# A change to a kernel

A Trainium2 kernel in raw Bass. Each change is traced through the code before it is run; then its result is given, and at the end why.

## The inputs

From the reference program:

~~~python
kernel_name = 'mk_perceiver_d2_seqx_r2_0c2e60'
~~~

The reference program's inputs, by name, type and shape:

~~~text
x: float32 [4, 128, 512]
ctx_1024: float32 [4, 2048, 512]
L0_xattn_Wq: float32 [512, 512]
L0_xattn_bq: float32 [512]
L0_xattn_Wk: float32 [512, 512]
L0_xattn_bk: float32 [512]
L0_xattn_Wv: float32 [512, 512]
L0_xattn_bv: float32 [512]
L0_xattn_Wo: float32 [512, 512]
L0_xattn_bo: float32 [512]
L0_attn_W_in: float32 [2320, 512]
L0_attn_conv_w: float32 [1280, 4]
L0_attn_conv_b: float32 [1280]
L0_attn_dt_bias: float32 [16]
L0_attn_A_log: float32 [16]
L0_attn_D_param: float32 [16]
L0_attn_norm_w: float32 [1024]
L0_attn_W_out: float32 [512, 1024]
L0_ffn_gate_w: float32 [8, 512]
L0_ffn_gate_b: float32 [8]
L0_ffn_expert_bias: float32 [8]
L0_ffn_w1: float32 [8, 512, 2048]
L0_ffn_b1: float32 [8, 2048]
L0_ffn_w2: float32 [8, 2048, 512]
L0_ffn_b2: float32 [8, 512]
L1_xattn_w_q: float32 [512, 512]
L1_xattn_b_q: float32 [512]
L1_xattn_w_kv: float32 [512, 1024]
L1_xattn_b_kv: float32 [1024]
L1_xattn_w_out: float32 [512, 512]
L1_xattn_b_out: float32 [512]
L1_attn_Wq: float32 [512, 512]
L1_attn_bq: float32 [512]
L1_attn_Wk: float32 [512, 512]
L1_attn_bk: float32 [512]
L1_attn_Wv: float32 [512, 512]
L1_attn_bv: float32 [512]
L1_attn_Wo: float32 [512, 512]
L1_attn_bo: float32 [512]
L1_ffn_gate_w: float32 [8, 512]
L1_ffn_w_gate: float32 [8, 256, 512]
L1_ffn_w_up: float32 [8, 256, 512]
L1_ffn_w_down: float32 [8, 512, 256]
~~~

## The kernel

This version passes the check below. Parts that the changes do not touch are left out, as marked.

~~~python
from contextlib import ExitStack
import math
import concourse.bass as bass
from concourse import mybir
F32 = mybir.dt.float32
ALU = mybir.AluOpType
ACT = mybir.ActivationFunctionType
AX = mybir.AxisListType
P = 128
B = 4
T = B * P
D = 512
KD = D // P
Z = 2048
ZB = 512
NZB = Z // ZB
ZC = Z // P
H = 16
DK = D // H
G = H // 4
DI = 1024
# ... lines 22 to 25 left out
E = 8
# ... lines 27 to 32 left out
COL = {}
_n = 0
for _name, _w in (("bq0", 4), ("bk0", 4), ("bq1", 4), ("bk1", 4), ("bv1x", 4), ("bq2", 4), ("bk2", 4),
                  ("conv_w", CB * TAPS), ("conv_b", CB), ("b1", E * FF // P),
                  ("gate0", KD * E), ("gate1", KD * E)):
    COL[_name] = (_n, _n + _w)
    _n += _w
# ... lines 40 to 46 stand in the diff
    _n += _w
NROW = _n
class Tiles:
    def __init__(self, sems, plan, banks=8):
        self.ready, self.read = sems[0], {"act": sems[1], "dve": sems[2]}
        self.banks = banks
        self.number, self.reader, self.count = {}, {}, {}
# ... lines 54 to 60 left out
    def bank(self, key):
        return self.number[key] % self.banks
# ... lines 63 to 67 left out
    def wait_ready(self, eng, key):
        eng.wait_ge(self.ready, self.number[key] + 1)
    def wait_read(self, eng, key):
        eng.wait_ge(self.read[self.reader[key]], self.count[key])
    def signal(self, key):
        return self.read[self.reader[key]]
def build(nc, a, out):
    ctx = ExitStack()
    with ctx:
        def sb(name, shape):
# ... lines 78 to 88 stand in the diff
        causal = sb("causal", [P, 4, P])
        ones8 = sb("ones8", [E, P])
        ramp8 = sb("ramp8", [P, E])
        stats = sb("stats", [P, B, 6])
        mv = sb("mv", [P, B, 2])
        small = sb("small", [P, 8, B])
        gat = sb("gat", [P, 6, B * E])
# ... lines 96 to 111 stand in the diff
            v = arena[0:dt_p, at * 512:at * 512 + n]
            if len(shape) == 2:
                v = v.rearrange("p (a b) -> p a b", a=shape[0])
# ... lines 115 to 134 stand in the diff
        sig = part(56, 4, D)
        dtx = part(0, B, DI)
        xD = part(9, B, DI)
        seg = part(27, 4, 4 * P)
        decay = part(31, 4, 4 * P)
        GT = part(35, B, P)
# ... lines 141 to 147 stand in the diff
        hT = [part(8 * NW + 4 * n, 4, T) for n in range(2)]
        b2 = part(8 * NW + 8, D, dt_p=E)
        onehotT = part(8 * NW + 9, T, dt_p=E)
# ... lines 151 to 168 left out
        ps = ctx.enter_context(nc.psum_tensor("ps", [P, 8, 512], F32))
        def col(name, i=0):
            return cols[:, COL[name][0] + i:COL[name][0] + i + 1]
        def row(name):
            return rows[:, ROW[name][0]:ROW[name][1]]
        consts_made = sem("consts_made")
        consts_loaded = sem("consts_loaded")
        x_loaded = sem("x_loaded")
        w0_loaded = sem("w0_loaded")
# ... lines 178 to 180 left out
        rstd_guess = [sem(f"rstd_guess{n}") for n in range(6)]
        xn_ready = [sem(f"xn_ready{n}") for n in range(6)]
# ... lines 183 to 205 stand in the diff
        conv_acc = sem("conv_acc")
        conv_ready = sem("conv_ready")
# ... lines 208 to 249 left out
        tiles1 = Tiles(s1, plan1)
# ... lines 251 to 265 left out
        tiles2 = Tiles(s2, plan2)
# ... lines 267 to 283 left out
        QSCALE = 1.0 / math.sqrt(DK)
# ... lines 285 to 287 left out
        def _(sp):
            def wait_in_loop(semaphore, value):
                sp.wait_ge(semaphore, value)
# ... lines 291 to 311 stand in the diff
            with sp.Fori(0, E) as e:
                for q in range(4):
# ... lines 314 to 318 left out
            sp.wait_ge(quarter_done, 4 * E + NW)
            sp.wait_ge(y_added, E + 1)
            sp.dma_start(ctx_head, a["ctx_head"]).then_inc(wDE_loaded, 16)
# ... lines 322 to 325 left out
            sp.wait_ge(tiles3.ready, tiles3.number[("o4", B - 1)] + 1)
# ... lines 327 to 332 left out
            sp.wait_ge(y_added, E + 1 + B)
            sp.dma_start(out.rearrange("b p d -> p b d"), X[:]).then_inc(stored, 16)
            sp.wait_ge(stored, 16)
        @block.gpsimd
        def _(pool):
            pool.memset(ident[:], 0.0).then_inc(consts_made, 1)
            pool.memset(upper[:], 1.0).then_inc(consts_made, 1)
# ... lines 340 to 348 stand in the diff
                               base=0, pattern=[[1, P]], channel_multiplier=-1).then_inc(consts_made, 1)
            pool.affine_select(out=later[:], in_=later[:], compare_op=ALU.is_gt, fill=0.0,
                               base=0, pattern=[[-1, P]], channel_multiplier=1).then_inc(consts_made, 1)
# ... lines 352 to 359 stand in the diff
        def _(act):
            steps = [0]
            def step(ins):
                steps[0] += 1
                ins.then_inc(act_step, 1)
                act.wait_ge(act_step, steps[0])
            def rstd_start(n):
                act.wait_ge(var_ready[n], 1)
                step(act.activation(small[:, 1], small[:, 0], ACT.Ln))
                act.activation(small[:, 1], small[:, 1], ACT.Exp, scale=-0.5).then_inc(rstd_guess[n], 1)
            def turn_read(tiles, st, dst):
                for b in range(B):
                    tiles.wait_ready(act, (st, "turn", b))
                    act.activation(dst[:, :, b * P:(b + 1) * P],
# ... lines 374 to 406 stand in the diff
            act.wait_ge(pad_zero, 1)
            preb = pre.rearrange("p m (b t) -> p m b t", b=B)
            for m in range(CB):
                tiles2.wait_ready(act, ("xbc", m))
                act.activation(preb[:, m, :, TAPS - 1:], ps[:, tiles2.bank(("xbc", m))].rearrange("p (b t) -> p b t", b=B),
                               ACT.Copy).then_inc(tiles2.read["act"], 1)
            act.wait_ge(dt_in, 1)
            act.activation(dts[:, 2], dts[:, 1], ACT.Exp, scale=-1.0).then_inc(dt_step_act, 1)
            act.wait_ge(dt_in, 2)
            act.activation(dts[:, 4], dts[:, 3], ACT.Ln).then_inc(dt_step_act, 1)
            act.activation(rinv[:, 0], row("a_log"), ACT.Exp).then_inc(dt_step_act, 1)
# ... lines 418 to 457 left out
            with act.Fori(0, E) as e:
                for q in range(4):
                    act.wait_ge(quarter_done, e * 4 + q - 1 + NW)
                    for m in range(4):
                        act.wait_ge(h_tile, e * 16 + q * 4 + m + 1)
                        act.activation(hT[q % 2][:, m], ps[:, m % 2], ACT.Relu,
                                       bias=cols[:, bass.ds(e * 16 + (COL["b1"][0] + 4 * q + m), 1)])\
                           .then_inc(h_written, 1)
            def small_attention(st, norm, kbias, wait_w):
                rstd_start(norm)
                turn_read(tiles3, "n" + st, xnT)
                for m in range(G):
                    tiles3.wait_ready(act, ("k" + st, m))
                    act.activation(kT[:, m], ps[:, tiles3.bank(("k" + st, m))], ACT.Identity,
                                   bias=col(kbias, m)).then_inc(tiles3.read["act"], 1)
# ... lines 473 to 504 left out
            tiles3.wait_ready(act, "choiceT")
            act.activation(choiceT[:], ps[0:E, tiles3.bank("choiceT")], ACT.Copy).then_inc(tiles3.read["act"], 1)
# ... lines 507 to 513 left out
        def _(dve):
            steps = [0]
# ... lines 516 to 527 left out
            def layernorm(n):
# ... lines 529 to 537 left out
                for b in range(B):
                    dve.tensor_scalar(xn[:, b], X[:, b], mv[:, b, 0:1], small[:, 1, b:b + 1],
                                      ALU.subtract, ALU.mult).then_inc(xn_ready[n], 1)
            def add_output(tiles, st, bias=None):
# ... lines 542 to 545 left out
                for b in range(B):
                    tiles.wait_ready(dve, (st, b))
# ... lines 548 to 605 stand in the diff
                tiles2.wait_ready(dve, ("dt", b))
                dve.tensor_tensor(dts[:, 0, b * H:(b + 1) * H], ps[:, tiles2.bank(("dt", b)), 0:H],
                                  row("dt_bias"), ALU.add).then_inc(tiles2.read["dve"], 1)
            tiles2.wait_read(dve, ("dt", B - 1))
            step(dve.tensor_scalar(dts[:, 8], dts[:, 0], -1.0, None, ALU.mult))
            dve.tensor_tensor(dts[:, 1], dts[:, 0], dts[:, 8], ALU.max).then_inc(dt_in, 1)
            dve.wait_ge(dt_step_act, 1)
            dve.tensor_scalar(dts[:, 3], dts[:, 2], 1.0, None, ALU.add).then_inc(dt_in, 1)
# ... lines 614 to 698 left out
            def gating(tiles, st, bias):
                for b in range(B):
                    tiles.wait_ready(dve, (st, b))
                    o = slice(b * E, (b + 1) * E)
                    src = ps[:, tiles.bank((st, b)), 0:E]
# ... lines 704 to 742 left out
            def small_attention(st, norm, qbias, vbias, obias):
# ... lines 744 to 760 left out
                for b in range(B):
                    for g in range(G):
                        n = b * G + g
                        tiles3.wait_ready(dve, ("s" + st, b, g))
                        src = ps[:, tiles3.bank(("s" + st, b, g))]
# ... lines 766 to 786 left out
                    src = ps[:, tiles3.bank(("pv" + st, b))]
# ... lines 788 to 820 left out
            tiles3.wait_read(dve, "choiceT")
# ... lines 822 to 840 left out
        def _(pe):
            def turn(tiles, st, src, wait):
                for b in range(B):
                    wait(b)
                    tiles.wait_free(pe, (st, "turn", b))
                    for k in range(KD):
                        ins = pe.transpose(ps[:, tiles.bank((st, "turn", b)), k * P:(k + 1) * P],
                                           src[:, b, k * P:(k + 1) * P], ident[:])
                    ins.then_inc(tiles.ready, 1)
            def by_channel(tiles, key, w, m, xT, width=P):
                tiles.wait_free(pe, key)
                for k in range(KD):
                    ins = pe.matmul(ps[:, tiles.bank(key)], w[:, k, m * P:(m + 1) * P], xT[:, k],
                                    start=(k == 0), stop=(k == KD - 1))
                ins.then_inc(tiles.ready, 1)
            def by_token(tiles, key, xT, b, w, lo, hi, chunks=KD):
                tiles.wait_free(pe, key)
                for k in range(chunks):
# ... lines 859 to 948 stand in the diff
            tiles2.wait_read(pe, ("n1", "turn", B - 1))
            pe.wait_ge(wB_loaded, 48)
# ... lines 951 to 1102 left out
            tiles3.wait_free(pe, "choiceT")
            for b in range(B):
                ins = pe.transpose(ps[0:E, tiles3.bank("choiceT"), b * P:(b + 1) * P], choice[:, b], ident[:])
            ins.then_inc(tiles3.ready, 1)
            tiles3.wait_read(pe, "choiceT")
# ... lines 1108 to 1130 left out
def _chunks(w):
    i, o = w.shape
    return w.reshape(i // 128, 128, o).transpose(1, 0, 2)
def kernel(**inputs):
# ... lines 1135 to 1139 left out
    kvw, kvb = v["L1_xattn_w_kv"], v["L1_xattn_b_kv"]
    ctx = v["ctx_1024"]
    w_in = v["L0_attn_W_in"].T
    d_xbc, d_dt = DI, DI + CB * P
    arrays = {
# ... lines 1145 to 1152 stand in the diff
        "w1": v["L0_ffn_w1"].reshape(E, KD, P, 4, FQ).transpose(0, 3, 2, 1, 4),
        "w2": v["L0_ffn_w2"].reshape(E, 4, 4, P, D).transpose(0, 1, 3, 2, 4),
        "b2": v["L0_ffn_b2"],
# ... lines 1156 to 1164 left out
    gates = [v[n].T.reshape(KD, P, E).transpose(1, 0, 2).reshape(P, KD * E) for n in ("L0_ffn_gate_w", "L1_ffn_gate_w")]
    arrays["cols"] = np.concatenate([
        _cols(v["L0_xattn_bq"]), _cols(v["L0_xattn_bk"]), _cols(v["L1_xattn_b_q"]), _cols(kvb[:D]), _cols(kvb[D:]),
# ... lines 1168 to 1174 stand in the diff
    assert arrays["in_cols"].shape == (P, NCOL)
    nc = bacc.Bacc("TRN2", target_bir_lowering=False, num_devices=1)
# ... lines 1177 to 1182 left out
~~~

## The check

Each version is built for the chip and then run in the instruction-level simulator with its race detector on. The run must end, and the outputs must be finite and agree with the reference within bounds. A version can fail by a data race, a semaphore race, a deadlock, NaN or inf, wrong values, a read of memory that it has not written, or a refusal by the build. The simulator fills memory that was never written with NaN and refuses most reads of bytes that still belong to an earlier tile.

## Change 1, to the kernel above

~~~diff
--- before.py
+++ after.py
@@ -40,7 +40,7 @@
 NCOL = _n
 ROW = {}
 _n = 0
-for _name, _w in (("bv0", D), ("bo0", D), ("bv1", D), ("bo1", D), ("bv2", D), ("bo2", D),
+for _name, _w in (("bo0", D), ("bv1", D), ("bo1", D), ("bv2", D), ("bo2", D),
                   ("norm_w", DI), ("d_param", DI), ("dt_bias", H), ("a_log", H),
                   ("gate_b", E), ("expert_b", E)):
     ROW[_name] = (_n, _n + _w)
@@ -78,11 +78,16 @@
             return ctx.enter_context(nc.sbuf_tensor(name, shape, F32))
         def sem(name):
             return ctx.enter_context(nc.semaphore(name))
+        F32R = mybir.dt.float32r
+        def overlay(name, at, shape, dt=F32):
+            size = 4 * math.prod(shape[1:])
+            assert at + size <= OVERLAY, name
+            return nc.alloc_sbuf_tensor_at(name, shape, dt, offset=overlay_at + at)
         X = sb("X", [P, B, D])
         xn = sb("xn", [P, B, D])
-        xnT = sb("xnT", [P, KD, T])
         cols = sb("cols", [P, NCOL])
-        rows = sb("rows", [P, NROW])
+        bv0 = sb("bv0", [P, D])
+        heads_of = sb("heads_of", [P, 4])
         ident = sb("ident", [P, P])
         upper = sb("upper", [P, P])
         later = sb("later", [P, P])
@@ -96,16 +101,40 @@
         topv = sb("topv", [P, 4, B])
         onehot = sb("onehot", [P, B, E])
         choice = sb("choice", [P, B, E])
-        choiceT = sb("choiceT", [E, T])
-        choiceE = sb("choiceE", [E, 2, T])
         csum_blk = sb("csum_blk", [P, B * NZB, KD])
         csum = sb("csum", [P, KD, B])
         negmax = sb("negmax", [P, 2, 4])
-        rsum = sb("rsum", [P, H, 2])
+        rsum = sb("rsum", [P, 2, 4, 2])
+        osum = sb("osum", [P, 3, 4])
+        obuf = sb("obuf", [P, P])
         rinv = sb("rinv", [P, 4, H])
-        dts = sb("dts", [P, 10, B * H])
-        ARENA = 148 * 256
-        arena = sb("arena", [P, ARENA])
+        KB = 1024
+        OVERLAY = 178 * KB
+        overlay_at = -(-nc.sbuf_base // 32) * 32
+        sb("fence", [P, (OVERLAY + 32) // 4])
+        ctx_raw = overlay("ctx_raw", 0, [P, KD, ZB])
+        ctx_hi = overlay("ctx_hi", 8 * KB, [P, NZB, KD, ZB], F32R)
+        ctx_lo = overlay("ctx_lo", 40 * KB, [P, NZB, KD, ZB], F32R)
+        KT_hi = [overlay(f"KT_hi{n}", (72 + 16 * n) * KB, [P, Z], F32R) for n in range(2)]
+        KT_lo = [overlay(f"KT_lo{n}", (80 + 16 * n) * KB, [P, Z], F32R) for n in range(2)]
+        V = [overlay(f"V{n}", (104 + 16 * n) * KB, [P, ZC, 2, P], F32R) for n in range(2)]
+        xnT0 = overlay("xnT0", 120 * KB, [P, KD, T])
+        wq0 = overlay("wq0", 128 * KB, [P, KD, D])
+        probs = overlay("probs", 136 * KB, [P, Z])
+        probsT = overlay("probsT", 144 * KB, [P, 2, 2, 4, P], F32R)
+        w_raw = overlay("w_raw", 152 * KB, [P, 2 * KD, P])
+        w_hi = overlay("w_hi", 156 * KB, [P, 2, 2 * KD, P], F32R)
+        w_lo = overlay("w_lo", 164 * KB, [P, 2, 2 * KD, P], F32R)
+        q_heads = overlay("q_heads", 172 * KB, [P, 4, P])
+        q_hi = overlay("q_hi", 174 * KB, [P, 4, P], F32R)
+        q_lo = overlay("q_lo", 176 * KB, [P, 4, P], F32R)
+        ARENA = 136 * 256
+        arena = overlay("arena", 0, [P, ARENA])
+        xnT = overlay("xnT", 136 * KB, [P, KD, T])
+        rows = overlay("rows", 144 * KB, [P, NROW])
+        choiceT = overlay("choiceT", 165 * KB, [E, T])
+        choiceE = overlay("choiceE", 167 * KB, [E, 2, T])
+        dts = overlay("dts", 171 * KB, [P, 10, B * H])
         def part(at, *shape, dt_p=P):
             n = math.prod(shape)
             assert at * 512 + n <= ARENA, (at, shape)
@@ -115,20 +144,10 @@
             if len(shape) == 3:
                 v = v.rearrange("p (a b c) -> p a b c", a=shape[0], b=shape[1])
             return v
-        wk0 = part(0, KD, D)
-        wv0 = part(4, KD, D)
-        wo0 = part(8, KD, D)
-        qT0 = part(12, G, T)
-        qb = part(16, G, P)
-        ctx_in = part(17, 2, KD, ZB)
-        KT = part(25, G, Z)
-        wq0 = part(25, KD, D)
-        V = part(41, ZC, D)
-        probs = part(57, 2, Z)
-        probsT = part(65, ZC, P)
         w_zdt = part(0, KD, DI + H)
         w_xbc = part(9, KD, CB * P)
         w_out = part(19, DI // P, D)
+        wo0 = part(27, KD, D)
         pre = part(27, CB, B * (P + TAPS - 1))
         conv = part(38, CB, T)
         zsil = part(48, B, DI)
@@ -141,7 +160,7 @@
         gated = part(48, B, DI)
         gT = part(38, DI // P, T)
         xtok = part(60, B, DI)
-        sqj = part(68, DI)
+        sqj = part(36, DI)
         NW = 4
         w1q = [part(4 * n, KD, FQ) for n in range(NW)]
         w2q = [part(4 * (NW + n), 4, D) for n in range(NW)]
@@ -183,23 +202,32 @@
         s1 = [sem("s1_ready"), sem("s1_act"), sem("s1_dve")]
         s2 = [sem("s2_ready"), sem("s2_act"), sem("s2_dve")]
         s3 = [sem("s3_ready"), sem("s3_act"), sem("s3_dve")]
-        ctx_loaded = [sem("ctx_loaded0"), sem("ctx_loaded1")]
+        ctx_loaded = sem("ctx_loaded")
+        ctx_split = sem("ctx_split")
         ctx_summed = sem("ctx_summed")
-        k_tile = sem("k_tile")
-        k_written = sem("k_written")
-        v_tile = sem("v_tile")
-        v_written = sem("v_written")
-        q_copied = sem("q_copied")
+        w_loaded = sem("w_loaded")
+        w_split = sem("w_split")
+        pool_step = sem("pool_step")
+        q_ready = sem("q_ready")
+        q_masked = sem("q_masked")
+        q_hi_made = sem("q_hi_made")
+        w_hi_made = sem("w_hi_made")
+        ctx_hi_made = sem("ctx_hi_made")
+        kv_tile = sem("kv_tile")
+        kv_hi = sem("kv_hi")
+        kv_lo = sem("kv_lo")
         scores_ready = sem("scores_ready")
+        max_part = sem("max_part")
         max_ready = sem("max_ready")
         probs_ready = sem("probs_ready")
         turned = sem("turned")
-        probsT_act = sem("probsT_act")
-        probsT_dve = sem("probsT_dve")
+        probsT_hi = sem("probsT_hi")
+        probsT_lo = sem("probsT_lo")
         pv_done = sem("pv_done")
+        norm_step = sem("norm_step")
         o_written = sem("o_written")
-        max_part = sem("max_part")
-        norm_step = sem("norm_step")
+        wo0_loaded = sem("wo0_loaded")
+        rows_loaded = sem("rows_loaded")
         wB_loaded = sem("wB_loaded")
         z_sig = sem("z_sig")
         conv_sig = sem("conv_sig")
@@ -291,21 +319,42 @@
                 sp.sem_inc(sp_waited, 1)
             sp.dma_start(X[:], a["x"].rearrange("b p d -> p b d")).then_inc(x_loaded, 16)
             sp.dma_start(cols[:], a["cols"]).then_inc(consts_loaded, 16)
-            sp.dma_start(rows[:], a["rows"]).then_inc(consts_loaded, 16)
-            sp.dma_start(wq0, a["wq0"]).then_inc(w0_loaded, 16)
-            sp.dma_start(wk0, a["wk0"]).then_inc(w0_loaded, 16)
-            sp.dma_start(wv0, a["wv0"]).then_inc(w0_loaded, 16)
-            sp.dma_start(wo0, a["wo0"]).then_inc(w0_loaded, 16)
-            with sp.Fori(0, B) as b:
-                for n in range(NZB):
-                    wait_in_loop(v_tile, (b * NZB + n) * 4 + 4)
-                    wait_in_loop(ctx_summed, b * NZB + n + 1)
-                    sp.dma_start(ctx_in[:, n % 2], a["ctxT"][bass.ds(b, 1), n].rearrange("o p k z -> (o p) k z"))\
-                      .then_inc(ctx_loaded[n % 2], 16)
-            sp.wait_ge(o_written, B + 1)
-            sp.wait_ge(tiles2.ready, tiles2.number[("o0", B - 1)] + 1)
+            sp.dma_start(bv0[:], a["bv0"]).then_inc(consts_loaded, 16)
+            sp.dma_start(wq0[:], a["wq0"]).then_inc(w0_loaded, 16)
+            def load_weights(n, group):
+                if n is not None:
+                    wait_in_loop(w_split, n)
+                sp.dma_start(w_raw[:], a["w_kv0"][group]).then_inc(w_loaded, 16)
+            def load_context(m, batch, j):
+                if m is not None:
+                    wait_in_loop(ctx_split, m)
+                    wait_in_loop(ctx_summed, m)
+                sp.dma_start(ctx_raw[:], a["ctxT"][batch, j]).then_inc(ctx_loaded, 16)
+            load_weights(None, 0)
+            load_context(None, 0, 0)
+            load_weights(1, 1)
+            for j in range(1, NZB):
+                load_context(j, 0, j)
+            def loads(b, last):
+                for g in range(G):
+                    if not last or g < 2:
+                        load_weights(b * G + (g + 2), (g + 2) % G)
+                    if g >= 1 and not last:
+                        for j in ([0] if g == 1 else [1, 2, 3] if g == 2 else []):
+                            m = b * NZB + (NZB + j)
+                            wait_in_loop(ctx_split, m)
+                            wait_in_loop(ctx_summed, m)
+                            sp.dma_start(ctx_raw[:], a["ctxT"][bass.ds(b + 1, 1), j].rearrange("o p k z -> (o p) k z"))\
+                              .then_inc(ctx_loaded, 16)
+            with sp.Fori(0, B - 1) as b:
+                loads(b, False)
+            loads(B - 1, True)
+            sp.wait_ge(kv_tile, 2 * NZB * G * B)
+            sp.dma_start(wo0, a["wo0"]).then_inc(wo0_loaded, 16)
             for dst, src in ((w_xbc, "w_xbc"), (w_zdt, "w_zdt"), (w_out, "w_out")):
                 sp.dma_start(dst, a[src]).then_inc(wB_loaded, 16)
+            sp.wait_ge(o_written, B * G + 2)
+            sp.dma_start(rows[:], a["rows"]).then_inc(rows_loaded, 16)
             sp.wait_ge(tiles2.ready, tiles2.number[("mo", B - 1)] + 1)
             sp.wait_ge(tiles2.read["dve"], tiles2.count[("mo", B - 1)])
             sp.dma_start(b2, a["b2"]).then_inc(b2_loaded, 16)
@@ -340,9 +389,13 @@
             pool.memset(later[:], 1.0).then_inc(consts_made, 1)
             pool.memset(causal[:], 0.0).then_inc(consts_made, 1)
             pool.memset(ones8[:], 1.0).then_inc(consts_made, 1)
+            pool.memset(heads_of[:], 0.0).then_inc(consts_made, 1)
             pool.iota(ramp8[:], [[-1, E]], base=E, channel_multiplier=0, allow_small_or_imprecise_dtypes=True)\
                 .then_inc(consts_made, 1)
-            pool.wait_ge(consts_made, 6)
+            pool.wait_ge(consts_made, 7)
+            for r in range(4):
+                pool.memset(heads_of[r * DK:(r + 1) * DK, r:r + 1], 1.0).then_inc(consts_made, 1)
+                pool.wait_ge(consts_made, 8 + r)
             pool.affine_select(out=ident[:], in_=ident[:], compare_op=ALU.not_equal, fill=1.0,
                                base=0, pattern=[[-1, P]], channel_multiplier=1).then_inc(consts_made, 1)
             pool.affine_select(out=upper[:], in_=upper[:], compare_op=ALU.is_ge, fill=0.0,
@@ -352,8 +405,54 @@
             pool.affine_select(out=causal[:], in_=causal[:], compare_op=ALU.is_gt, fill=-MASK,
                                base=0, pattern=[[0, 4], [-1, P]], channel_multiplier=1)\
                 .then_inc(consts_made, 1)
+            def split(hi, lo, raw, steps, sem_out, sem_step):
+                pool.sem_inc(pool_step, 1)
+                pool.tensor_copy(hi, raw).then_inc(sem_step, 1)
+                pool.wait_ge(sem_step, steps)
+                pool.tensor_tensor(lo, raw, hi.bitcast(F32), ALU.subtract).then_inc(sem_out, 1)
+            def split_weights(n, slot):
+                pool.wait_ge(w_loaded, (n + 1) * 16)
+                split(w_hi[:, slot], w_lo[:, slot], w_raw[:], n + 1, w_split, w_hi_made)
+            def split_context(m, j):
+                pool.wait_ge(ctx_loaded, (m + 1) * 16)
+                split(ctx_hi[:, j], ctx_lo[:, j], ctx_raw[:], m + 1, ctx_split, ctx_hi_made)
+            def split_queries(n, src):
+                pool.tensor_tensor(q_heads[:], src, heads_of[:].unsqueeze(2).to_broadcast([P, 4, P]), ALU.mult)\
+                    .then_inc(q_masked, 1)
+                pool.wait_ge(q_masked, n + 1)
+                split(q_hi[:], q_lo[:], q_heads[:], n + 1, q_ready, q_hi_made)
+            def queries(batch, g):
+                v = xn[:, batch, g * P:(g + 1) * P] if isinstance(batch, int) else \
+                    xn[:, bass.ds(batch, 1), g * P:(g + 1) * P].rearrange("p o t -> p (o t)")
+                return v.unsqueeze(1).to_broadcast([P, 4, P])
+            pool.wait_ge(consts_made, 15)
+            split_weights(0, 0)
+            split_context(0, 0)
+            split_weights(1, 1)
+            tiles1.wait_read(pool, ("q0", G - 1))
+            split_queries(0, queries(0, 0))
+            for j in range(1, NZB):
+                split_context(j, j)
+            def batch_splits(b, last):
+                for g in range(G):
+                    n = b * G + g
+                    if not last or g < 2:
+                        pool.wait_ge(kv_tile, n * 8 + 8)
+                        split_weights(n + 2, g % 2)
+                    if g == 2 and not last:
+                        for j in range(3):
+                            pool.wait_ge(kv_tile, b * 32 + 2 * (12 + j + 1))
+                            split_context(b * NZB + (NZB + j), j)
+                    if not last or g < G - 1:
+                        pool.wait_ge(scores_ready, n * 8 + 8)
+                        split_queries(n + 1, queries(b + 1 if g == G - 1 else b, (g + 1) % G))
+                    if g == 2 and not last:
+                        pool.wait_ge(kv_tile, b * 32 + 32)
+                        split_context(b * NZB + (NZB + 3), 3)
+            with pool.Fori(0, B - 1) as b:
+                batch_splits(b, False)
+            batch_splits(B - 1, True)
             pool.wait_ge(tiles2.ready, tiles2.number[("o0", B - 1)] + 1)
-            pool.wait_ge(o_written, B + 1)
             pool.memset(pre.rearrange("p m (b t) -> p m b t", b=B)[:, :, :, 0:TAPS - 1], 0.0)\
                 .then_inc(pad_zero, 1)
         @block.scalar
@@ -374,33 +473,51 @@
                                    ps[:, tiles.bank((st, "turn", b))].rearrange("p (k t) -> p k t", k=KD),
                                    ACT.Copy).then_inc(tiles.read["act"], 1)
             rstd_start(0)
-            turn_read(tiles1, "n0", xnT)
+            turn_read(tiles1, "n0", xnT0)
             act.wait_ge(consts_loaded, 32)
-            with act.Fori(0, B) as b:
-                for n in range(NZB):
-                    for g in range(G):
-                        act.wait_ge(k_tile, b * NZB * G + n * G + g + 1)
-                        act.activation(KT[:, g, n * ZB:(n + 1) * ZB], ps[:, g % 2], ACT.Identity,
-                                       bias=col("bk0", g)).then_inc(k_written, 1)
-                def exps(h):
-                    act.wait_ge(max_ready, b * H + h + 1)
-                    if h >= 2:
-                        act.wait_ge(turned, (b * H + h - 1) * 4)
-                    for c in range(2):
-                        act.activation(probs[:, h % 2, c * 1024:(c + 1) * 1024],
-                                       ps[:, 2 * c:2 * c + 2].rearrange("p a z -> p (a z)"), ACT.Exp,
-                                       bias=negmax[:, h % 2, 0:1], accum_out=rsum[:, h, c:c + 1])\
-                           .then_inc(probs_ready, 1)
-                def turn_half(h):
-                    for j in range(0, 4, 2):
-                        act.wait_ge(turned, (b * H + h) * 4 + j + 1)
-                        act.activation(probsT[:, 4 * j:4 * j + 4], ps[:, 4 + j % 2].rearrange("p (c q) -> p c q", c=4),
-                                       ACT.Copy).then_inc(probsT_act, 1)
-                for h in range(H + 1):
-                    if h < H:
-                        exps(h)
-                    if h >= 1:
-                        turn_half(h - 1)
+            def k_rounded(t, g, j):
+                act.wait_ge(kv_tile, 2 * t + 1)
+                act.activation(KT_hi[g % 2][:, j * ZB:(j + 1) * ZB], ps[:, 7], ACT.Identity, bias=col("bk0", g))\
+                   .then_inc(kv_hi, 1)
+            def v_rounded(t, g, j):
+                act.wait_ge(kv_tile, 2 * t + 2)
+                act.activation(V[g % 2][:, 4 * j:4 * j + 4, 0], ps[:, 7].rearrange("p (c d) -> p c d", c=4), ACT.Copy)\
+                   .then_inc(kv_hi, 1)
+            def exps(s, i):
+                act.wait_ge(max_ready, s + 1)
+                act.wait_ge(turned, 4 * s + 4)
+                for c in range(2):
+                    act.activation(probs[:, c * 1024:(c + 1) * 1024],
+                                   ps[:, 2 * c:2 * c + 2].rearrange("p a z -> p (a z)"), ACT.Exp,
+                                   bias=negmax[:, i % 2, 0:1], accum_out=rsum[:, (i // 4) % 2, i % 4, c:c + 1])\
+                       .then_inc(probs_ready, 1)
+            def probs_rounded(s, quarters):
+                for q in quarters:
+                    act.wait_ge(turned, 4 * s + (q + 1 + 4))
+                    act.wait_ge(pv_done, 4 * s + (q + 1))
+                    act.activation(probsT[:, q % 2, 0], ps[:, 4 + q % 2].rearrange("p (c q) -> p c q", c=4), ACT.Copy)\
+                       .then_inc(probsT_hi, 1)
+            def head(s, i, before=True, scores=True, project=True):
+                g, j = (i // 4 + 1) % G, i % 4
+                if before:
+                    probs_rounded(s - 1, (0, 1))
+                if project:
+                    k_rounded(s + 4, g, j)
+                if before:
+                    probs_rounded(s - 1, (2, 3))
+                if scores:
+                    exps(s, i)
+                if project:
+                    v_rounded(s + 4, g, j)
+            for j in range(NZB):
+                k_rounded(j, 0, j)
+                v_rounded(j, 0, j)
+            head(0, 0, before=False)
+            with act.Fori(0, B - 1) as b:
+                for i in range(1, H + 1):
+                    head(b * H + i, i)
+            for i in range(1, H + 1):
+                head((B - 1) * H + i, i, scores=i < H, project=i < H - G)
             turn_read(tiles2, "a0", xnT)
             rstd_start(1)
             turn_read(tiles2, "n1", xnT)
@@ -548,58 +665,91 @@
                     ins = dve.tensor_tensor(X[:, b], ps[:, tiles.bank((st, b))], X[:, b], ALU.add)
                     ins.then_inc(tiles.read["dve"], 1)
                 tiles.wait_read(dve, (st, B - 1))
-            dve.wait_ge(consts_made, 10)
+            dve.wait_ge(consts_made, 15)
             dve.wait_ge(x_loaded, 16)
             layernorm(0)
             dve.wait_ge(consts_loaded, 32)
             for m in range(G):
                 tiles1.wait_ready(dve, ("q0", m))
-                dve.tensor_scalar(qT0[:, m], ps[:, tiles1.bank(("q0", m))], col("bq0", m), QSCALE,
+                dve.tensor_scalar(xn[:, :, m * P:(m + 1) * P],
+                                  ps[:, tiles1.bank(("q0", m))].rearrange("p (b t) -> p b t", b=B), col("bq0", m), QSCALE,
                                   ALU.add, ALU.mult).then_inc(tiles1.read["dve"], 1)
             tiles1.wait_read(dve, ("q0", G - 1))
-            with dve.Fori(0, B) as b:
-                dve.wait_ge(o_written, b + 1)
-                dve.tensor_copy(qb, qT0[:, :, bass.ds(b * P, P)]).then_inc(q_copied, 1)
-                for n in range(NZB):
-                    dve.wait_ge(ctx_loaded[n % 2], (b * 2 + n // 2 + 1) * 16)
-                    dve.tensor_reduce(csum_blk[:, bass.ds(b * NZB + n, 1)].rearrange("p o k -> p (o k)"), ctx_in[:, n % 2], AX.X, ALU.add)\
-                       .then_inc(ctx_summed, 1)
-                    for c in range(4):
-                        dve.wait_ge(v_tile, b * ZC + n * 4 + c + 1 + 8)
-                        dve.tensor_tensor(V[:, n * 4 + c], ps[:, 2 + c % 2], row("bv0"), ALU.add)\
-                           .then_inc(v_written, 1)
-                def maxima(h):
-                    for c in range(2):
-                        dve.wait_ge(scores_ready, (b * H + h) * 2 + c + 1)
-                        ins = dve.tensor_reduce(negmax[:, h % 2, 1 + c:2 + c],
-                                                ps[:, 2 * c:2 * c + 2], AX.XY, ALU.max)
-                    ins.then_inc(max_part, 1)
-                    dve.wait_ge(max_part, b * H + h + 1)
-                    dve.tensor_scalar(negmax[:, h % 2, 0:1], negmax[:, h % 2, 1:2], negmax[:, h % 2, 2:3], -1.0,
-                                      ALU.max, ALU.mult).then_inc(max_ready, 1)
-                def turn_half(h):
-                    for j in range(1, 4, 2):
-                        dve.wait_ge(turned, (b * H + h) * 4 + j + 1)
-                        dve.tensor_copy(probsT[:, 4 * j:4 * j + 4],
-                                        ps[:, 4 + j % 2].rearrange("p (c q) -> p c q", c=4))\
-                           .then_inc(probsT_dve, 1)
-                for h in range(H + 1):
-                    if h < H:
-                        maxima(h)
-                    if h >= 1:
-                        turn_half(h - 1)
-                dve.wait_ge(probs_ready, (b + 1) * 2 * H + 2)
-                dve.tensor_tensor(rinv[:, 0], rsum[:, :, 0], rsum[:, :, 1], ALU.add).then_inc(norm_step, 1)
-                dve.wait_ge(norm_step, b * 3 + 1)
-                dve.tensor_scalar(rinv[:, 1], rinv[:, 0], 1e-10, None, ALU.add).then_inc(norm_step, 1)
-                dve.wait_ge(norm_step, b * 3 + 2)
-                dve.reciprocal(rinv[:, 2], rinv[:, 1]).then_inc(norm_step, 1)
-                dve.wait_ge(norm_step, b * 3 + 3)
-                dve.wait_ge(pv_done, (b + 1) * H)
-                dve.tensor_tensor(xn[:, bass.ds(b, 1)].rearrange("p o (h d) -> p (o h) d", h=H),
-                                  ps[:, 6].rearrange("p (h d) -> p h d", h=H),
-                                  rinv[:, 2].unsqueeze(2).to_broadcast([P, H, DK]), ALU.mult)\
-                   .then_inc(o_written, 1)
+            def k_rest(t, g, j):
+                dve.wait_ge(kv_hi, 2 * t + 1)
+                o = slice(j * ZB, (j + 1) * ZB)
+                dve.scalar_tensor_tensor(KT_lo[g % 2][:, o], ps[:, 7], col("bk0", g), KT_hi[g % 2][:, o].bitcast(F32),
+                                         ALU.add, ALU.subtract).then_inc(kv_lo, 1)
+            def v_rest(t, g, j):
+                dve.wait_ge(kv_hi, 2 * t + 2)
+                dve.tensor_tensor(V[g % 2][:, 4 * j:4 * j + 4, 1], ps[:, 7].rearrange("p (c d) -> p c d", c=4),
+                                  V[g % 2][:, 4 * j:4 * j + 4, 0].bitcast(F32), ALU.subtract).then_inc(kv_lo, 1)
+            def context_sum(m):
+                dve.wait_ge(ctx_loaded, m * 16 + 16)
+                dst = csum_blk[:, m] if isinstance(m, int) else \
+                    csum_blk[:, bass.ds(m, 1)].rearrange("p o k -> p (o k)")
+                dve.tensor_reduce(dst, ctx_raw[:], AX.X, ALU.add).then_inc(ctx_summed, 1)
+            def maxima(s, i):
+                for c in range(2):
+                    dve.wait_ge(scores_ready, 2 * s + c + 1)
+                    ins = dve.tensor_reduce(negmax[:, i % 2, 1 + c:2 + c], ps[:, 2 * c:2 * c + 2], AX.XY, ALU.max)
+                ins.then_inc(max_part, 1)
+                dve.wait_ge(max_part, s + 1)
+                dve.tensor_scalar(negmax[:, i % 2, 0:1], negmax[:, i % 2, 1:2], negmax[:, i % 2, 2:3], -1.0,
+                                  ALU.max, ALU.mult).then_inc(max_ready, 1)
+            def probs_rest(s, quarters):
+                for q in quarters:
+                    dve.wait_ge(probsT_hi, 4 * s + (q + 1))
+                    dve.tensor_tensor(probsT[:, q % 2, 1], ps[:, 4 + q % 2].rearrange("p (c q) -> p c q", c=4),
+                                      probsT[:, q % 2, 0].bitcast(F32), ALU.subtract).then_inc(probsT_lo, 1)
+            def group_output(n, i, batch):
+                g = (i // 4) % G
+                O = ps[:, 6, (g % 2) * 256:(g % 2 + 1) * 256].rearrange("p (h a d) -> p h a d", h=4, a=2)
+                o4 = obuf[:].rearrange("p (h d) -> p h d", h=4)
+                steps_n = [0]
+                def own(ins):
+                    steps_n[0] += 1
+                    ins.then_inc(norm_step, 1)
+                    dve.wait_ge(norm_step, n * 6 + steps_n[0])
+                dve.wait_ge(pv_done, n * 16 + 16 + 2)
+                own(dve.tensor_tensor(osum[:, 0], rsum[:, g % 2, :, 0], rsum[:, g % 2, :, 1], ALU.add))
+                own(dve.tensor_scalar(osum[:, 1], osum[:, 0], 1e-10, None, ALU.add))
+                own(dve.reciprocal(osum[:, 2], osum[:, 1]))
+                own(dve.tensor_tensor(o4, bv0[:, g * P:(g + 1) * P].rearrange("p (h d) -> p h d", h=4),
+                                      osum[:, 0].unsqueeze(2).to_broadcast([P, 4, DK]), ALU.mult))
+                own(dve.tensor_tensor(o4, O[:, :, 0], o4, ALU.add))
+                own(dve.tensor_tensor(o4, O[:, :, 1], o4, ALU.add))
+                dst = xn[:, batch, g * P:(g + 1) * P] if isinstance(batch, int) else \
+                    xn[:, bass.ds(batch, 1), g * P:(g + 1) * P].rearrange("p o t -> p (o t)")
+                dve.tensor_tensor(dst.rearrange("p (h d) -> p h d", h=4), o4,
+                                  osum[:, 2].unsqueeze(2).to_broadcast([P, 4, DK]), ALU.mult).then_inc(o_written, 1)
+            def head(s, i, b=None, before=True, scores=True, project=True, more_context=True):
+                g, j = (i // 4 + 1) % G, i % 4
+                if scores:
+                    maxima(s, i)
+                if before:
+                    probs_rest(s - 1, (0, 1))
+                if project:
+                    k_rest(s + 4, g, j)
+                if before:
+                    probs_rest(s - 1, (2, 3))
+                if more_context and 9 <= i <= 12:
+                    context_sum(b * NZB + (NZB + i - 9))
+                if project:
+                    v_rest(s + 4, g, j)
+                if before and i % 4 == 0:
+                    group_output(b * G + (i // 4 - 1), i - 1, b)
+            for j in range(NZB):
+                context_sum(j)
+                k_rest(j, 0, j)
+                v_rest(j, 0, j)
+            head(0, 0, before=False)
+            with dve.Fori(0, B - 1) as b:
+                for i in range(1, H + 1):
+                    head(b * H + i, i, b)
+            for i in range(1, H + 1):
+                head((B - 1) * H + i, i, B - 1, scores=i < H, project=i < H - G, more_context=False)
+            dve.wait_ge(rows_loaded, 16)
             add_output(tiles2, "o0", "bo0")
             layernorm(1)
             for b in range(B):
@@ -859,90 +1009,118 @@
                     ins = pe.matmul(ps[:, tiles.bank(key), 0:hi - lo], xT[:, k, b * P:(b + 1) * P], w[:, k, lo:hi],
                                     start=(k == 0), stop=(k == chunks - 1))
                 ins.then_inc(tiles.ready, 1)
-            pe.sem_inc(v_tile, 8)
-            pe.sem_inc(ctx_summed, 2)
-            pe.sem_inc(k_written, 2)
-            pe.sem_inc(v_written, 2)
+            pe.sem_inc(kv_lo, 1)
             pe.sem_inc(probs_ready, 2)
-            pe.sem_inc(probsT_act, 1)
-            pe.sem_inc(probsT_dve, 1)
-            pe.sem_inc(o_written, 1)
+            pe.sem_inc(turned, 4)
+            pe.sem_inc(probsT_lo, 2)
+            pe.sem_inc(pv_done, 2)
+            pe.sem_inc(o_written, 2)
             pe.sem_inc(quarter_done, NW)
             pe.sem_inc(h_written, 2)
             pe.sem_inc(y_added, 1)
             pe.sem_inc(expert_done, 2)
             pe.sem_inc(spread, 2)
             pe.sem_inc(hu_ready, 4)
-            pe.wait_ge(consts_made, 10)
+            pe.wait_ge(consts_made, 15)
             turn(tiles1, "n0", xn, lambda b: pe.wait_ge(xn_ready[0], b + 1))
             tiles1.wait_read(pe, ("n0", "turn", B - 1))
-            pe.wait_ge(w0_loaded, 64)
+            pe.wait_ge(w0_loaded, 16)
             for m in range(G):
-                by_channel(tiles1, ("q0", m), wq0, m, xnT)
+                by_channel(tiles1, ("q0", m), wq0, m, xnT0)
             tiles1.wait_read(pe, ("q0", G - 1))
-            with pe.Fori(0, B) as b:
-                pe.wait_ge(probs_ready, b * 2 * H + 2)
-                for n in range(NZB):
-                    pe.wait_ge(ctx_loaded[n % 2], (b * 2 + n // 2 + 1) * 16)
-                    for g in range(G):
-                        pe.wait_ge(k_written, b * NZB * G + n * G + g + 1)
-                        for k in range(KD):
-                            ins = pe.matmul(ps[:, g % 2], wk0[:, k, g * P:(g + 1) * P], ctx_in[:, n % 2, k],
-                                            start=(k == 0), stop=(k == KD - 1))
-                        ins.then_inc(k_tile, 1)
-                        c = g
-                        pe.wait_ge(v_written, b * ZC + n * 4 + c + 1)
-                        for k in range(KD):
-                            ins = pe.matmul(ps[:, 2 + c % 2], ctx_in[:, n % 2, k, c * P:(c + 1) * P], wv0[:, k],
-                                            start=(k == 0), stop=(k == KD - 1))
-                        ins.then_inc(v_tile, 1)
-                pe.wait_ge(q_copied, b + 1)
-                pe.wait_ge(k_written, (b + 1) * NZB * G + 2)
-                pe.wait_ge(v_written, (b + 1) * ZC + 2)
-                def scores(h):
-                    g, r = h // 4, h % 4
-                    for c in range(2):
-                        pe.wait_ge(probs_ready, (b * H + h) * 2 + c + 1)
-                        for z in range(2 * c, 2 * c + 2):
-                            ins = pe.matmul(ps[:, z], qb[r * DK:(r + 1) * DK, g, :],
-                                            KT[r * DK:(r + 1) * DK, g, z * ZB:(z + 1) * ZB], start=True, stop=True)
-                        ins.then_inc(scores_ready, 1)
-                def turn_probs(h, j):
-                    pe.wait_ge(probs_ready, (b * H + h) * 2 + j // 2 + 3)
-                    if j % 2 == 0:
-                        pe.wait_ge(probsT_act, (b * H + h) * 2 + j // 2 + 1)
-                    else:
-                        pe.wait_ge(probsT_dve, (b * H + h) * 2 + j // 2 + 1)
-                    for c in range(4 * j, 4 * j + 4):
-                        ins = pe.transpose(ps[:, 4 + j % 2, (c % 4) * P:(c % 4 + 1) * P],
-                                           probs[:, h % 2, c * P:(c + 1) * P], ident[:])
-                    ins.then_inc(turned, 1)
-                def values(h, j):
-                    if j % 2 == 0:
-                        pe.wait_ge(probsT_act, (b * H + h) * 2 + j // 2 + 2)
-                    else:
-                        pe.wait_ge(probsT_dve, (b * H + h) * 2 + j // 2 + 2)
-                    if h == 0 and j == 0:
-                        pe.wait_ge(o_written, b + 1)
-                    for c in range(4 * j, 4 * j + 4):
-                        ins = pe.matmul(ps[:, 6, h * DK:(h + 1) * DK], probsT[:, c],
-                                        V[:, c, h * DK:(h + 1) * DK], start=(c == 0), stop=(c == ZC - 1))
-                    if j == 3:
-                        ins.then_inc(pv_done, 1)
-                for h in range(H + 1):
-                    if h < H:
-                        scores(h)
-                    if h >= 1:
-                        turn_probs(h - 1, 0)
-                        turn_probs(h - 1, 1)
-                        values(h - 1, 0)
-                        turn_probs(h - 1, 2)
-                        values(h - 1, 1)
-                        turn_probs(h - 1, 3)
-                        values(h - 1, 2)
-                        values(h - 1, 3)
-            turn(tiles2, "a0", xn, lambda b: pe.wait_ge(o_written, B + 1))
+            def three(out, a_hi, a_lo, b_hi, b_lo, first, last):
+                pe.matmul(out, a_hi, b_hi, start=first, stop=False)
+                pe.matmul(out, a_hi, b_lo, start=False, stop=False)
+                return pe.matmul(out, a_lo, b_hi, start=False, stop=last)
+            def project_k(t, g, j):
+                pe.wait_ge(kv_lo, 2 * t + 1)
+                if j == 0:
+                    pe.wait_ge(w_split, group_of(t) + 1)
+                if g == 0:
+                    pe.wait_ge(ctx_split, block_of(t, j))
+                for k in range(KD):
+                    ins = three(ps[:, 7], w_hi[:, g % 2, k], w_lo[:, g % 2, k], ctx_hi[:, j, k], ctx_lo[:, j, k],
+                                k == 0, k == KD - 1)
+                ins.then_inc(kv_tile, 1)
+            def project_v(t, g, j):
+                pe.wait_ge(kv_lo, 2 * t + 2)
+                for c in range(4):
+                    for k in range(KD):
+                        o = slice(c * P, (c + 1) * P)
+                        ins = three(ps[:, 7, o], ctx_hi[:, j, k, o], ctx_lo[:, j, k, o],
+                                    w_hi[:, g % 2, KD + k], w_lo[:, g % 2, KD + k], k == 0, k == KD - 1)
+                ins.then_inc(kv_tile, 1)
+            def scores_of(s, i):
+                g, r = (i // 4) % G, i % 4
+                if r == 0:
+                    pe.wait_ge(q_ready, group_of(s) + 1)
+                    pe.wait_ge(kv_lo, 2 * s + 8 + 1)
+                for c in range(2):
+                    pe.wait_ge(probs_ready, 2 * s + c + 1)
+                    for z in range(2 * c, 2 * c + 2):
+                        o = slice(z * ZB, (z + 1) * ZB)
+                        ins = three(ps[:, z], q_hi[:, r], q_lo[:, r], KT_hi[g % 2][:, o], KT_lo[g % 2][:, o], True, True)
+                    ins.then_inc(scores_ready, 1)
+            def turn_probs(s, q):
+                pe.wait_ge(probs_ready, 2 * s + (q // 2 + 3))
+                pe.wait_ge(probsT_lo, 4 * s + (q + 1))
+                for c in range(4 * q, 4 * q + 4):
+                    ins = pe.transpose(ps[:, 4 + q % 2, (c % 4) * P:(c % 4 + 1) * P],
+                                       probs[:, c * P:(c + 1) * P], ident[:])
+                ins.then_inc(turned, 1)
+            def values(s, i, q):
+                g, r = (i // 4) % G, i % 4
+                pe.wait_ge(probsT_lo, 4 * s + (q + 3))
+                if q == 0 and r == 0:
+                    pe.wait_ge(o_written, group_of(s) + 1)
+                at = (g % 2) * 256 + r * 2 * DK
+                both = ps[:, 6, at:at + 2 * DK].rearrange("p (a d) -> p a d", a=2)
+                for c in range(4 * q, 4 * q + 4):
+                    pe.matmul(both, probsT[:, q % 2, 0, c % 4], V[g % 2][:, c, :, r * DK:(r + 1) * DK],
+                              start=(c == 0), stop=False)
+                    ins = pe.matmul(both[:, 0], probsT[:, q % 2, 1, c % 4], V[g % 2][:, c, 0, r * DK:(r + 1) * DK],
+                                    start=False, stop=(c == ZC - 1))
+                ins.then_inc(pv_done, 1)
+            now = [None, 0]
+            def group_of(s):
+                return s // 4 if isinstance(s, int) else now[0] * G + now[1] // 4
+            def block_of(t, j):
+                return (t // 16) * NZB + j + 1 if isinstance(t, int) else (now[0] + 1) * NZB + j + 1
+            def head(s, i, before=True, scores=True, project=True):
+                g, j = (i // 4 + 1) % G, i % 4
+                if scores:
+                    now[1] = i
+                    scores_of(s, i)
+                if before:
+                    turn_probs(s - 1, 0)
+                    turn_probs(s - 1, 1)
+                if project:
+                    now[1] = i + 4
+                    project_k(s + 4, g, j)
+                if before:
+                    now[1] = i - 1
+                    values(s - 1, i - 1, 0)
+                    turn_probs(s - 1, 2)
+                    values(s - 1, i - 1, 1)
+                    turn_probs(s - 1, 3)
+                if project:
+                    project_v(s + 4, g, j)
+                if before:
+                    values(s - 1, i - 1, 2)
+                    values(s - 1, i - 1, 3)
+            for j in range(NZB):
+                project_k(j, 0, j)
+                project_v(j, 0, j)
+            head(0, 0, before=False)
+            with pe.Fori(0, B - 1) as b:
+                now[0] = b
+                for i in range(1, H + 1):
+                    head(b * H + i, i)
+            for i in range(1, H + 1):
+                head((B - 1) * H + i, i, scores=i < H, project=i < H - G)
+            turn(tiles2, "a0", xn, lambda b: pe.wait_ge(o_written, B * G + 2))
             tiles2.wait_read(pe, ("a0", "turn", B - 1))
+            pe.wait_ge(wo0_loaded, 16)
             for b in range(B):
                 by_token(tiles2, ("o0", b), xnT, b, wo0, 0, D)
             turn(tiles2, "n1", xn, lambda b: pe.wait_ge(xn_ready[1], b + 1))
@@ -1145,8 +1323,11 @@
         "x": v["x"],
         "ctxT": ctx.reshape(B, NZB, ZB, KD, P).transpose(0, 1, 4, 3, 2),
         "ctx_head": ctx[:, :P].reshape(B, P, KD, P).transpose(3, 2, 0, 1).reshape(P, KD, T),
-        "wq0": _chunks(v["L0_xattn_Wq"].T), "wk0": _chunks(v["L0_xattn_Wk"].T),
-        "wv0": _chunks(v["L0_xattn_Wv"].T), "wo0": _chunks(v["L0_xattn_Wo"].T),
+        "wq0": _chunks(v["L0_xattn_Wq"].T),
+        "w_kv0": np.stack([_chunks(v[n].T).reshape(P, KD, G, P) for n in ("L0_xattn_Wk", "L0_xattn_Wv")])
+            .transpose(3, 1, 0, 2, 4).reshape(G, P, 2 * KD, P),
+        "bv0": np.broadcast_to(v["L0_xattn_bv"], (P, D)),
+        "wo0": _chunks(v["L0_xattn_Wo"].T),
         "w_xbc": _chunks(w_in[:, d_xbc:d_dt]),
         "w_zdt": _chunks(np.concatenate([w_in[:, :DI], w_in[:, d_dt:]], axis=1)),
         "w_out": _chunks(v["L0_attn_W_out"].T),
@@ -1168,7 +1349,7 @@
         _cols(v["L1_attn_bq"]), _cols(v["L1_attn_bk"]), conv_w, _cols(v["L0_attn_conv_b"]),
         _cols(v["L0_ffn_b1"].reshape(-1)), *gates], axis=1)
     arrays["rows"] = np.broadcast_to(np.concatenate([
-        v["L0_xattn_bv"], v["L0_xattn_bo"], kvb[D:], v["L1_xattn_b_out"], v["L1_attn_bv"], v["L1_attn_bo"],
+        v["L0_xattn_bo"], kvb[D:], v["L1_xattn_b_out"], v["L1_attn_bv"], v["L1_attn_bo"],
         v["L0_attn_norm_w"], np.repeat(v["L0_attn_D_param"], HD), v["L0_attn_dt_bias"], v["L0_attn_A_log"],
         v["L0_ffn_gate_b"], v["L0_ffn_expert_bias"]])[None], (P, NROW))
     arrays = {f"in_{n}": np.ascontiguousarray(x) for n, x in arrays.items()}
~~~

### Trace

1. Hunks in order.
- `ROW` loses `bv0`; `bv0`, `heads_of` become tensors.
- `overlay()` places tensors by address in a 178 KiB `fence`; the arena shrinks to 136 KiB; `xnT`, `rows`, `choiceT`, `choiceE`, `dts` move into the overlay; new F32R tensors `ctx_hi/lo`, `KT_hi/lo`, `V`, `probsT`, `w_hi/lo`, `q_hi/lo`.
- `wo0` moves to part 27, `sqj` to part 36.
- New semaphores.
- SP: single buffers `w_raw`, `ctx_raw`; late loads of `wo0`, `rows`.
- Pool: `heads_of`, hi/lo splits; its `o_written` wait goes.
- ACT, DVE, PE: a pipelined `head()`; bank 7 for K and V, banks 0-3 scores, 4-5 transposes, 6 output.
- Host: `w_kv0`, `bv0`.

2. Space. Overlay 178 KiB + 32 B; `X`, `xn` 16 KiB; `bv0` 2; `ident`, `upper`, `later` 1.5; `causal` 2; `ones8`, `obuf` 1; `gat` 0.75; small tensors about 1.3. That is about 202.6 KiB before `cols`. `CB`, `TAPS`, `FF` and lines 151 to 168 are left out, so the byte total cannot be formed. Inside: `xtok` ends at part 68, exactly `ARENA`; `q_lo` ends at 178 KiB; `dts` is 2560 B at 171 KiB; `rows` is 5·512 + 2·1024 + 48 = 4656 floats, 18.2 KiB, ending below 165.

3. Operands. Pool touches SBUF only. Each DVE instruction has one PSUM input at most; `scalar_tensor_tensor` has its SBUF tensor and pointer scalar both at partition 0. DMAs land in F32 tensors only, so no cast is asked of SP. The `heads_of` memsets start at partitions 0, 32, 64, 96. Whether the build takes F32R outputs from Pool, ACT and DVE, or a float32r matmul with 32 or 128 columns, the Trainium skill does not say; this stays open.

4. `consts_made`: six memsets and the iota give 7; four memsets with waits 8 to 11; four selects give 15, the value Pool, DVE and PE await.

5. Bank 7. `kv_lo` starts at 1. `project_k(t)` waits 2t+1, meaning 2t real increments, through `v_rest(t-1)`. `project_v(t)` waits 2t+2, through `k_rest(t)`. ACT reads at `kv_tile` 2t+1 and 2t+2; DVE reads after `kv_hi`, so the two readers never overlap. t runs 0..63: the last `project` is i=11, s=59. `kv_tile` ends at 128 = `2 * NZB * G * B`. In `project_v` each column block's group ends before the next `start`, which clears bits, not data.

6. `KT` and `V` slots. Group n+1 is projected during heads of group n. Head s=4 writes `V[0][0:4]` (t=8) after PE's `values(3, 0)`, which is issued before `project_v`; chunks 8 to 15 read by `values(3, 2..3)` are rewritten only at t=10, 11. `KT[0]` is rewritten after `scores_of(3)`. Matmuls complete in program order per the Trainium skill, "PSUM — Partial Sum Buffer", and the increment sits on the matmul. `scores_of` at s=4 waits `kv_lo` 17, through `v_rest(7)`, written in head 3. `V1` overlays `xnT0`, `wq0` (120 to 136 KiB): first written at t=4, after the `q0` matmuls.

7. The single `probs`. `exps(s)` waits `turned` 4s+4, base 4: all transposes of head s-1. `turn_probs(s, q)` waits `probs_ready` 2s+3 or 2s+4, base 2: half c of `exps(s)`. `scores_of(s)` half c waits 2s+c+1, which is `exps(s-1, c)` done. DVE's `maxima` precede `exps` through `max_ready`, so banks 0-3 have one engine at a time.

8. `probsT` slots. `probs_rounded(s, q)` waits `pv_done` 4s+q+1, base 2: `values` two quarters back, same slot. `turn_probs` waits `probsT_lo` 4s+q+1, base 2: both readers of that bank two quarters back. `values` waits 4s+q+3: its own quarter. Closed.

9. Cycle test in head s. PE: scores(s), turn 0, 1, `project_k`, values 0, turn 2, values 1, turn 3, `project_v`. DVE: `maxima(s)`, rest 0, 1, `k_rest`, rest 2, 3. ACT rounds quarter 3 after turn 3, which precedes `project_v` on PE; `k_rest` needs `project_k` and ACT's `k_rounded`, which follows roundings 0 and 1. `exps(s)` follows all four roundings. No cycle.

10. Bank 6, the suspicion. In head s=4 (i=4), DVE's `group_output(0)` waits `pv_done` 18, base 2: `values(3, 3)`. It then reads `ps[:, 6, 0:256]` in its fifth and sixth instructions. PE's next write of bank 6 is `values(4, 4, 0)` in head 5, into columns 256 onward. It waits `o_written >= group_of(4) + 1 = 2`, and `pe.sem_inc(o_written, 2)` already supplies 2. That wait covers only the group two back, the same half. Are different columns of one bank safe? The same skill page says two engines on one bank and quadrant collide even at disjoint columns, so another wait must order them.

11. The other wait of `values(4, 4, 0)` is `probsT_lo >= 16 + 3 = 19`, base 2: `probs_rest(4, 0)`. DVE issues it in head 5, after `maxima(5)` and after `group_output(0)` in head 4. The reads of bank 6 are each followed by `dve.wait_ge(norm_step, ...)` in `own`, so they have completed before DVE issues anything later. The chain read, `norm_step` wait, `probs_rest`, `probsT_lo`, PE closes it. The same holds for n=1..15.

12. `rsum` slot g%2 is rewritten by `exps(8)`, which waits `max_ready` 9, far after `group_output(0)`. `obuf` and `osum[:, 2]` are rewritten in the next `group_output` after many DVE waits, and behind `pv_done`.

13. Queries in `xn`. DVE writes `xn` after `q0` matmuls, which follow all turns. Pool reads block (b, g) for group n; `group_output(n)` overwrites it after `pv_done`, downstream of `q_ready` n+1. `split_queries(n+1)` waits `scores_ready` 8n+8, all scores of group n. Layout: `xn[:, b, m*P:]` holds channel by token, matching `q_hi[:, r]` as stationary; the mask zeroes other heads.

14. Weights and context. `split_weights(n+2)` into slot g%2 waits `kv_tile` 8n+8, the end of group n's projections. 16 loads, 16 splits: 2 + 12 + 2. At g=2, `split_context(j)` waits 32b+26+2j, through t=16b+12+j, the last user of block j; those run in heads 8 to 11. Pool's `split_queries(n+1)` for head 12 sits behind j=0..2, which need `ctx_summed` from DVE heads 9, 10: context 4 needs sums 0..3, context 5 needs `context_sum(4)` at i=9, context 6 needs i=10. SP loads weights 4 (after `w_split` 4), contexts 5 to 7, then weights 5; Pool's order agrees. In the loop, i=12 gives `now[1]=16`: `w_split` 4b+5, `block_of` (b+1)·4+j+1. One DMA per semaphore is in flight.

15. Late loads. After `kv_tile` 128, `w_zdt`, `w_xbc`, `w_out`, `wo0` fill 0 to 62 KiB (`w_out` ends at part 27, `wo0` 54 to 62 KiB), all inside `ctx_raw/hi/lo`, whose readers are done. `rows` covers `probsT` and `w_*` after `o_written` 18. `xnT` covers `probs` after the `a0` turn. DVE waits `rows_loaded`; ACT's `a_log` read is behind `dt_in`. `wo0` under `pre`: Pool's memset waits `("o0", B-1)`. The uses of `sqj` (overlapping `pre`) are left out.

16. Values: bias enters as `bv0 * sum`, scaled by the reciprocal; the hi/lo product drops only lo·lo.

17. No printed line shows a fault. The riskiest access is PE's write of bank 6 beside DVE's read, closed by `pe.wait_ge(probsT_lo, 4 * s + (q + 3))`. Open risks are the F32R operands, space and `sqj`. The forecast is a pass.

Verdict before the run: it passes the check (chance of passing: 57 in 100).

### Result

The version passed the check.

## Why change 1 passed

A near version failed with a data race:

~~~text
RaceCondition: Single-core race (core 0)
WRITE(heads_of) without proper synchronization with prior op WRITE(heads_of) which is Pool instruction #10, but this WRITE is only synchronized with Pool instructions through #4.
Prior Instruction I-291 :  PL Memset out=[dt.float32@heads_of_set:[[4, 128], [1, 1]]] mode=Const constant=0 
Current Instruction I-292 :  PL Memset out=[dt.float32@heads_of_set:[[4, 32], [1, 1]]] mode=Const constant=1065353216 
~~~

From that version to this one:

~~~diff
--- before.py
+++ after.py
@@ -390,10 +390,11 @@
             pool.memset(causal[:], 0.0).then_inc(consts_made, 1)
             pool.memset(ones8[:], 1.0).then_inc(consts_made, 1)
-            for r in range(4):
-                pool.memset(heads_of[:, r:r + 1], 0.0)
-                pool.memset(heads_of[r * DK:(r + 1) * DK, r:r + 1], 1.0)
+            pool.memset(heads_of[:], 0.0).then_inc(consts_made, 1)
             pool.iota(ramp8[:], [[-1, E]], base=E, channel_multiplier=0, allow_small_or_imprecise_dtypes=True)\
                 .then_inc(consts_made, 1)
-            pool.wait_ge(consts_made, 6)
+            pool.wait_ge(consts_made, 7)
+            for r in range(4):
+                pool.memset(heads_of[r * DK:(r + 1) * DK, r:r + 1], 1.0).then_inc(consts_made, 1)
+                pool.wait_ge(consts_made, 8 + r)
             pool.affine_select(out=ident[:], in_=ident[:], compare_op=ALU.not_equal, fill=1.0,
                                base=0, pattern=[[-1, P]], channel_multiplier=1).then_inc(consts_made, 1)
@@ -406,4 +407,5 @@
                 .then_inc(consts_made, 1)
             def split(hi, lo, raw, steps, sem_out, sem_step):
+                pool.sem_inc(pool_step, 1)
                 pool.tensor_copy(hi, raw).then_inc(sem_step, 1)
                 pool.wait_ge(sem_step, steps)
@@ -424,5 +426,5 @@
                     xn[:, bass.ds(batch, 1), g * P:(g + 1) * P].rearrange("p o t -> p (o t)")
                 return v.unsqueeze(1).to_broadcast([P, 4, P])
-            pool.wait_ge(w0_loaded, 16)
+            pool.wait_ge(consts_made, 15)
             split_weights(0, 0)
             split_context(0, 0)
@@ -664,5 +666,5 @@
                     ins.then_inc(tiles.read["dve"], 1)
                 tiles.wait_read(dve, (st, B - 1))
-            dve.wait_ge(consts_made, 10)
+            dve.wait_ge(consts_made, 15)
             dve.wait_ge(x_loaded, 16)
             layernorm(0)
@@ -1020,5 +1022,5 @@
             pe.sem_inc(spread, 2)
             pe.sem_inc(hu_ready, 4)
-            pe.wait_ge(consts_made, 10)
+            pe.wait_ge(consts_made, 15)
             turn(tiles1, "n0", xn, lambda b: pe.wait_ge(xn_ready[0], b + 1))
             tiles1.wait_read(pe, ("n0", "turn", B - 1))
~~~

The near version's run shows that the setup of `heads_of` on Pool could break. The tensor is written twice over the same bytes: zeros on all 128 partitions, then ones on 32 partitions per column.

The near version issued `pool.memset(heads_of[:, r:r + 1], 0.0)` and then `pool.memset(heads_of[r * DK:(r + 1) * DK, r:r + 1], 1.0)` with no wait between them. The message names that pair: I-291, 128 partitions, constant 0, and I-292, 32 partitions, constant 1065353216, the bits of 1.0. The rule comes from the message: a second Pool write of the same bytes must be synchronized with the first. The Trainium skill, "GPSIMD Engine Reference", agrees that consecutive Pool instructions are not a barrier between Q7 cores.

This version zeroes once with `pool.memset(heads_of[:], 0.0).then_inc(consts_made, 1)`. `pool.wait_ge(consts_made, 7)` counts six memsets and the iota, so the zeros have landed before any one is written. Each ones memset increments, giving 8 to 11, and four selects give 15. `pool.wait_ge(consts_made, 15)` puts Pool's read of `heads_of` in `split_queries` behind all of them; DVE and PE wait for 15 too.

For r = 1 to 3 the two writes start at different partitions, so different cores write the same bytes, a real hazard on trn2 (not run).

The trace in hindsight. Step 4 held the deciding count, 7, then 8 to 11, then 15, but never asked whether the two writes of `heads_of` are ordered.

Step 14 says "context 4 needs sums 0..3, context 5 needs `context_sum(4)` at i=9, context 6 needs i=10", and that j=0..2 need "DVE heads 9, 10"; these recount correctly, as do the counts of steps 5 to 11. Two statements are false in part, and neither changes the verdict. Step 11 says "The same holds for n=1..15", but the chain through `probsT_lo` holds for n=1..14 only: no `values` follows `group_output(15)`, and PE's later work waits on `pe.wait_ge(o_written, B * G + 2)`. Step 15 says `rows` covers `w_*`, but `rows` ends near 162.2 KiB and `w_lo` starts at 164 KiB, so it covers only `w_raw` and part of `w_hi`.

Step 2 could not form the space total, and step 15 left the uses of `sqj` open; both rested on left-out lines. The result settles, for build and simulator only, space, the F32R operands of step 3 and `sqj`.

To carry over. When a change builds a constant on Pool by filling a tensor and then overwriting part of it, check that a wait on the fill's semaphore, or another wait or an explicit drain that covers the fill, stands between the two instructions. Then recount every wait on the fill's semaphore, on all engines, against the new total.
